# A change to a kernel

A Trainium2 kernel in Tile for eight cores. Each change is traced through the code before it is run; then its result is given, and at the end why.

## The reference

~~~python
import numpy as np
import jax
import jax.numpy as jnp
def _softmax(x, axis=-1):
    return jax.nn.softmax(x, axis=axis)
def _gelu(x):
    return jax.nn.gelu(x, approximate=True)
def _silu(x):
    return jax.nn.silu(x)
def _sigmoid(x):
    return jax.nn.sigmoid(x)
def _layernorm(x, axis=-1, eps=1e-05):
    m = jnp.mean(x, axis=axis, keepdims=True)
    v = jnp.var(x, axis=axis, keepdims=True)
    return (x - m) / jnp.sqrt(v + eps)
def _scatter_add(tgt, idx, src, axis=0):
    return tgt.at[idx].add(src)
def _segment_sum(src, seg, n):
    return jax.ops.segment_sum(src, seg, n)
kernel_name = 'mk_seq_preln_d1_jaxref_r8_ea6a46'
def setup_float32(seed: int=0):
    np.random.seed(seed)
    _w = jnp.asarray
    def _L0_attn_setup():
        import jax, jax.numpy as jnp
        import numpy as np
        NQ, NKV, HD, SW = (32, 8, 64, 64)
        QM = NQ // NKV
        def _rope_tables(L):
            inv_freq = (1.0 / 1024.0) ** jnp.linspace(0.0, 1.0, HD // 4)
            inv_freq = jnp.concatenate([inv_freq, jnp.zeros(HD // 4)])
            theta = jnp.arange(L, dtype=jnp.float32)[:, None] * inv_freq[None, :]
            return (jnp.cos(theta), jnp.sin(theta))
        def _apply_rope(x, cos, sin):
            x1, x2 = jnp.split(x, 2, axis=-1)
            return jnp.concatenate([x1 * cos + x2 * sin, -x1 * sin + x2 * cos], axis=-1)
        key = jax.random.key(0)
        k1, k2, k3 = jax.random.split(key, 3)
        B, L, D = (1, 256, 256)
        x = jax.random.normal(k1, (B, L, D), jnp.float32)
        W_qkv = jax.random.normal(k2, (D, (NQ + 2 * NKV) * HD), jnp.float32) * 0.02
        W_out = jax.random.normal(k3, (NQ * HD, D), jnp.float32) * 0.02
        s = jnp.zeros((1, NKV, QM), jnp.float32)
        return {'x': x, 'W_qkv': W_qkv, 'W_out': W_out, 's': s}
    _L0_attn_in = _L0_attn_setup()
    def _L0_ffn_setup():
        import math
        import jax, jax.numpy as jnp
        import numpy as np
        NUM_EXPERTS = 8
        TOP_K = 2
        CAP_FACTOR = 1.25
        D_MODEL = 256
        D_HIDDEN = 1024
        B, S = (4, 256)
        key = jax.random.key(0)
        ks = jax.random.split(key, 6)
        x = jax.random.normal(ks[0], (B, S, D_MODEL), dtype=jnp.float32)
        gating_w = jax.random.normal(ks[1], (D_MODEL, NUM_EXPERTS), dtype=jnp.float32) * (1.0 / math.sqrt(D_MODEL))
        w1 = jax.random.normal(ks[2], (NUM_EXPERTS, D_MODEL, D_HIDDEN), dtype=jnp.float32) * (1.0 / math.sqrt(D_MODEL))
        b1 = jnp.zeros((NUM_EXPERTS, D_HIDDEN), dtype=jnp.float32)
        w2 = jax.random.normal(ks[3], (NUM_EXPERTS, D_HIDDEN, D_MODEL), dtype=jnp.float32) * (1.0 / math.sqrt(D_HIDDEN))
        b2 = jnp.zeros((NUM_EXPERTS, D_MODEL), dtype=jnp.float32)
        return {'x': x, 'gating_w': gating_w, 'w1': w1, 'b1': b1, 'w2': w2, 'b2': b2}
    _L0_ffn_in = _L0_ffn_setup()
    _d = {'L0_attn_x': _L0_attn_in['x'], 'L0_attn_W_qkv': _L0_attn_in['W_qkv'], 'L0_attn_W_out': _L0_attn_in['W_out'], 'L0_attn_s': _L0_attn_in['s'], 'L0_ffn_gating_w': _L0_ffn_in['gating_w'], 'L0_ffn_w1': _L0_ffn_in['w1'], 'L0_ffn_b1': _L0_ffn_in['b1'], 'L0_ffn_w2': _L0_ffn_in['w2'], 'L0_ffn_b2': _L0_ffn_in['b2']}
    _x0 = _d['L0_attn_x']
    _d['L0_attn_x'] = jax.random.normal(jax.random.fold_in(jax.random.key(0), 1), (4, 512, 256), dtype=_x0.dtype)
    del _x0
    return _d
def reference_float32(L0_attn_x, L0_attn_W_qkv, L0_attn_W_out, L0_attn_s, L0_ffn_gating_w, L0_ffn_w1, L0_ffn_b1, L0_ffn_w2, L0_ffn_b2):
    def _L0_attn_ref(x, W_qkv, W_out, s):
        import jax, jax.numpy as jnp
        import numpy as np
        NQ, NKV, HD, SW = (32, 8, 64, 64)
        QM = NQ // NKV
        def _rope_tables(L):
            inv_freq = (1.0 / 1024.0) ** jnp.linspace(0.0, 1.0, HD // 4)
            inv_freq = jnp.concatenate([inv_freq, jnp.zeros(HD // 4)])
            theta = jnp.arange(L, dtype=jnp.float32)[:, None] * inv_freq[None, :]
            return (jnp.cos(theta), jnp.sin(theta))
        def _apply_rope(x, cos, sin):
            x1, x2 = jnp.split(x, 2, axis=-1)
            return jnp.concatenate([x1 * cos + x2 * sin, -x1 * sin + x2 * cos], axis=-1)
        B, L, D = x.shape
        proj = x @ W_qkv
        q, k, v = jnp.split(proj, (NQ * HD, (NQ + NKV) * HD), axis=-1)
        cos, sin = _rope_tables(L)
        q = _apply_rope(q.reshape(B, L, NKV, QM, HD), cos[None, :, None, None, :], sin[None, :, None, None, :])
        k = _apply_rope(k.reshape(B, L, NKV, HD), cos[None, :, None, :], sin[None, :, None, :])
        v = v.reshape(B, L, NKV, HD)
        sm_scale = 1.0 / jnp.sqrt(jnp.float32(HD))
        attn = jnp.einsum('bqhmd,bkhd->bhmqk', q, k) * sm_scale
        q_pos = jnp.arange(L)[:, None]
        k_pos = jnp.arange(L)[None, :]
        mask = (q_pos >= k_pos) & (q_pos < k_pos + SW)
        attn = jnp.where(mask, -jnp.inf, attn)
        sink = jnp.broadcast_to(s[:, :, :, None, None], attn.shape[:-1] + (1,))
        w = jax.nn.softmax(jnp.concatenate([attn, sink], axis=-1), axis=-1)[..., :-1]
        out = jnp.einsum('bhmqk,bkhd->bqhmd', w, v).reshape(B, L, NQ * HD)
        return out @ W_out
    def _L0_ffn_ref(x, gating_w, w1, b1, w2, b2):
        import math
        import jax, jax.numpy as jnp
        import numpy as np
        NUM_EXPERTS = 8
        TOP_K = 2
        CAP_FACTOR = 1.25
        D_MODEL = 256
        D_HIDDEN = 1024
        B, S = (4, 256)
        b, s, d = x.shape
        x_flat = x.reshape(-1, d)
        T = x_flat.shape[0]
        num_items = T * TOP_K
        capacity = int(math.ceil(num_items / NUM_EXPERTS * CAP_FACTOR))
        gates = jax.nn.softmax(x_flat @ gating_w, axis=-1)
        topk_w, topk_idx = jax.lax.top_k(gates, TOP_K)
        norm_w = topk_w / (jnp.sum(topk_w, axis=-1, keepdims=True) + 1e-08)
        flat_e = topk_idx.reshape(-1)
        flat_t = jnp.repeat(jnp.arange(T, dtype=jnp.int32), TOP_K)
        flat_w = norm_w.reshape(-1)
        onehot = (flat_e[:, None] == jnp.arange(NUM_EXPERTS)[None, :]).astype(jnp.int32)
        pos_all = jnp.cumsum(onehot, axis=0) - 1
        position = jnp.take_along_axis(pos_all, flat_e[:, None].astype(jnp.int32), axis=1)[:, 0]
        valid = position < capacity
        pos_scatter = jnp.where(valid, position, capacity)
        buf = jnp.zeros((NUM_EXPERTS, capacity, d), dtype=x.dtype)
        buf = buf.at[flat_e, pos_scatter].set(x_flat[flat_t], mode='drop')
        h = jnp.maximum(jnp.einsum('ecd,edh->ech', buf, w1) + b1[:, None, :], 0.0)
        out_e = jnp.einsum('ech,ehd->ecd', h, w2) + b2[:, None, :]
        pos_gather = jnp.minimum(position, capacity - 1)
        gathered = out_e[flat_e, pos_gather]
        w_eff = jnp.where(valid, flat_w, 0.0)
        out_flat = jnp.zeros_like(x_flat).at[flat_t].add(gathered * w_eff[:, None])
        return out_flat.reshape(b, s, d)
    x = L0_attn_x
    x = x + _L0_attn_ref(_layernorm(x, axis=-1), L0_attn_W_qkv, L0_attn_W_out, L0_attn_s)
    x = x + _L0_ffn_ref(_layernorm(x, axis=-1), L0_ffn_gating_w, L0_ffn_w1, L0_ffn_b1, L0_ffn_w2, L0_ffn_b2)
    return x
_drawn_inputs = setup_float32
def setup_float32(seed=0):
    import zlib
    import numpy as np
    out = dict(_drawn_inputs(seed))
    spreads = {'L0_attn_s': (0.0, 0.1), 'L0_ffn_b1': (0.0, 0.1), 'L0_ffn_b2': (0.0, 0.1)}
    factors = {}
    for name, (base, spread) in spreads.items():
        noise = np.random.default_rng([zlib.crc32(name.encode()), seed]).standard_normal(out[name].shape)
        drawn = base * np.exp(spread * noise) if base else spread * noise
        out[name] = jnp.asarray(drawn.astype(out[name].dtype))
    for name, factor in factors.items():
        out[name] = (out[name] * factor).astype(out[name].dtype)
    return out
def setup_inputs():
    return {k: jnp.asarray(v).astype(jnp.bfloat16) for k, v in setup_float32(0).items()}
def reference(**inputs):
    out = reference_float32(**{k: v.astype(jnp.float32) for k, v in inputs.items()})
    return jax.tree.map(lambda v: v.astype(jnp.bfloat16), out)
~~~

## The kernel

This version passes the check below. Parts that the changes do not touch are left out, as marked.

~~~python
from contextlib import ExitStack
import numpy as np
import ml_dtypes
import concourse.tile as tile
import concourse.bass as bass
from concourse import mybir
from concourse.libnrt import PhysicalAddress, get_dma_mask_from_physical, logical_to_physical_core_id
F32 = mybir.dt.float32
BF16 = mybir.dt.bfloat16
I32 = mybir.dt.int32
U32 = mybir.dt.uint32
ALU = mybir.AluOpType
ACT = mybir.ActivationFunctionType
AX = mybir.AxisListType
GROUPS = [list(range(8))]
S = 96
SU = 16
SI = S // SU
NB = 2
SP = NB * SU
EARLY = 2
NT = 2 * NB
S0 = NT * SU
OFF = (0, SI - NT)
CAP = 640.0
def input_shard_spec():
    return {"L0_attn_x": (("core_a", "core_b"), "hbm", None)}
def _shared_consts():
    p = np.arange(128)
    ident = np.eye(128)
    tri = (p[:, None] < p[None, :]).astype(np.float64)
    ones = np.ones((128, 128))
    trim0 = tri - 256.0 * ident
    trim1 = -tri - (257.0 - S) * ident
    i8 = np.broadcast_to(np.arange(8), (128, 8))
    q = np.arange(256)
    m0 = 1.0 - ((q[None, :] >= p[:, None]) & (q[None, :] < p[:, None] + 64))
    iota = np.broadcast_to(np.repeat(np.arange(S) - 256.0, 8), (128, S * 8))
    return np.concatenate([ident, trim0, trim1, ones, m0, i8, iota], axis=1).astype(ml_dtypes.bfloat16)
# ... lines 40 to 57 left out
def bc(ap, dim, n):
    a = ap.unsqueeze(dim)
    shape = list(a.shape)
    shape[dim] = n
    return a.to_broadcast(shape)
def kernel(tc: tile.TileContext, ins: dict, outs: list) -> None:
# ... lines 64 to 69 left out
    V, A, G, PE = nc.vector, nc.scalar, nc.gpsimd, nc.tensor
    sconst = nc.inline_tensor(_shared_consts(), name="sconst")
    cconst = nc.inline_tensor(_core_consts(), name="cconst")
    with ExitStack() as es:
        const = es.enter_context(tc.tile_pool(name="const", bufs=1))
        big = es.enter_context(tc.tile_pool(name="big", bufs=1))
        work = es.enter_context(tc.tile_pool(name="work", bufs=2))
        small = es.enter_context(tc.tile_pool(name="small", bufs=2))
        PS = bass.MemoryType.PSUM
        ps_o = es.enter_context(tc.tile_pool(name="ps_o", bufs=2, space=PS))
        ps_m = es.enter_context(tc.tile_pool(name="ps_m", bufs=2, space=PS))
        scores = es.enter_context(ExitStack())
        ps_s = scores.enter_context(tc.tile_pool(name="ps_s", bufs=2, space=PS))
        A.preload_act_table_set("natural_log_exp_and_others")
        xt = big.tile([128, 2, 256], BF16, name="xt")
        nc.sync.dma_start(out=xt[:], in_=x_flat.rearrange("(t p) d -> p t d", p=128))
        cst = const.tile([128, 776], BF16, name="cst")
# ... lines 87 to 89 left out
        wq = big.tile([128, 2, 3072], BF16, name="wq")
# ... lines 91 to 94 left out
        cc_t = const.tile([128, 200], F32, name="cc_t")
# ... lines 96 to 98 left out
        wo = big.tile([128, 16, 256], BF16, name="wo")
        sink = const.tile([128, 32], BF16, name="sink")
        nc.scalar.dma_start(out=sink[:], in_=s_in.rearrange("o g m -> (o g m)").unsqueeze(0).to_broadcast([128, 32]))
        gwb = const.tile([128, 2, 8], BF16, name="gwb")
        nc.scalar.dma_start(out=gwb[:], in_=gw.rearrange("(k p) e -> p k e", p=128))
        w1s = big.tile([128, 2, 1024], BF16, name="w1s")
        w2s = big.tile([128, 8, 256], BF16, name="w2s")
        b1b = const.tile([128, 8], BF16, name="b1b")
        b2b = const.tile([128, 256], BF16, name="b2b")
        iota = const.tile([128, S * 8], BF16, name="iota")
        def late_loads():
            for t in (wo[:, 0, 0:1], w1s[:, 0, 0:1], w2s[:, 0, 0:1], iota[:, 0:1], b1b[:, 0:1], b2b[:, 0:1]):
                G.tensor_copy(t, kTf[:, 3, 0:1])
            nc.sync.dma_start(out=wo[:], in_=wout.rearrange("(b p) n -> p b n", p=128))
            nc.sync.dma_start(out=iota[:], in_=sconst[:, 776:776 + S * 8])
            nc.sync.dma_start(out=w1s[:], in_=w1[bass.ds(pid, 1), :, :].rearrange("o (k p) h -> p (o k) h", p=128))
            nc.sync.dma_start(out=w2s[:], in_=w2[bass.ds(pid, 1), :, :].rearrange("o (k p) h -> p (o k) h", p=128))
            nc.sync.dma_start(out=b1b[:], in_=b1[bass.ds(pid, 1), :].rearrange("o (k p) -> p (o k)", p=128))
            nc.sync.dma_start(out=b2b[:], in_=b2[bass.ds(pid, 1), :].to_broadcast([128, 256]))
            G.tensor_copy(b1f[:], b1b[:])
        epsc = const.tile([128, 1], F32, name="epsc")
        G.memset(epsc[:], 1e-5)
        warm = const.tile([128, 512], BF16, name="warm")
        G.memset(warm[:], 0.0)
        def rstd_of(mv, n, name, r=None):
            if r is None:
                r = small.tile([128, n], F32, name="rs" + name)
            ln = small.tile([128, n], F32, name="ln" + name)
            A.activation(ln[:], mv[:, :, 1], ACT.Ln, bias=epsc[:])
            A.activation(r[:], ln[:], ACT.Exp, scale=-0.5)
            return r
        def stats(src, mv):
            st = small.tile([128, 6], F32, name="bnst", bufs=4)
            V.bn_stats(st[:], src)
            V.bn_aggr(mv, st[:])
        qTa = big.tile([128, 4, 4, 256], BF16, name="qTa")
        qT = [qTa[:, j, :, :] for j in range(4)]
        kTo, kTf = (big.tile([128, 4, 256], BF16, name="kT" + n) for n in "of")
        vo, vf = (big.tile([128, 2, 8, 65], BF16, name="v" + n) for n in "of")
        aT = big.tile([128, 16, 256], BF16, name="aT")
        xnT = big.tile([128, 2, 256], BF16, name="xnT")
        G.memset(vo[:, :, :, 64:65], 1.0)
        def k_tile(kt):
            return (kTo, kTf)[kt // 2][:, :, (kt % 2) * 128:(kt % 2 + 1) * 128]
        def v_tile(kt):
            return (vo, vf)[kt // 2][:, kt % 2, :, :]
        den_all = big.tile([128, 8, 2, 4], F32, name="den_all")
        esink = const.tile([128, 32], F32, name="esink")
        m3 = const.tile([128, 64], BF16, name="m3")
        cs_v = cc_t[:, 0:128].rearrange("p (t c f j) -> p t c f j", t=2, c=2, f=2)
        def ln_tiles(ts, name):
            mv = small.tile([128, len(ts), 2], F32, name="mv" + name)
            xn = [work.tile([128, 256], BF16, name="xn") for t in ts]
            r = small.tile([128, len(ts)], F32, name="rs" + name)
            ln = small.tile([128, len(ts)], F32, name="ln" + name)
# ... lines 154 to 161 left out
        def ln_transpose(xn):
            for t in range(2):
                pt = ps_m.tile([128, 2, 128], BF16, name="pt", tag="m")
                for k in range(2):
                    PE.transpose(pt[:, k, :], xn[t][:, k * 128:(k + 1) * 128], ident)
                (A.copy if t == 0 else V.tensor_copy)(xnT[:, :, t * 128:(t + 1) * 128], pt[:])
        def project(pp, t, w):
            for k in range(2):
                PE.matmul(pp, lhsT=xnT[:, k, t * 128:(t + 1) * 128], rhs=w(k), start=(k == 0), stop=(k == 1))
        def q_cols(j):
            return lambda k: wq[:, k, j * 512:(j + 1) * 512].rearrange("p (g m d) -> p m g d", g=2, m=4)
        def rope(pp, nh, name, evac=None, eng=V, ts=slice(0, 2)):
            nt = ts.stop - ts.start
            r = work.tile([128, nt, nh * 64], BF16, name="r" + name)
            t1 = work.tile([128, nt, nh, 2, 16], BF16, name="t1" + name)
            t2 = work.tile([128, nt, nh, 2, 16], BF16, name="t2" + name)
# ... lines 178 to 181 left out
            def rotate():
                src = pp if evac is None else r[:]
                v, rv = view(src), view(r[:])
                cs, sn = cs_v[:, ts, 0, :, :], cs_v[:, ts, 1, :, :]
                eng.tensor_tensor(t1[:], v[:, :, :, :, 0, :], bc(cs, 2, nh), ALU.mult)
                for f in range(2):
                    eng.tensor_tensor(t2[:, :, :, f, :], v[:, :, :, 1 - f, 0, :], bc(sn[:, :, f, :], 2, nh), ALU.mult)
                if evac is None:
                    eng.tensor_copy(v16(r[:])[:, :, :, 1, :], v16(src)[:, :, :, 1, :])
                eng.tensor_tensor(rv[:, :, :, :, 0, :], t1[:], t2[:], ALU.add)
                return r
            return rotate
        def heads_T(pt, r, nb):
            for b in range(nb):
                for t in range(2):
                    PE.transpose(pt[:, b, t, :], r[:, t, b * 128:(b + 1) * 128], ident)
        def do_v(t, copy):
            pp = ps_o.tile([128, 512], F32, name="pv", tag="o")
            project(pp[:], t, lambda k: wq[:, k, 2560:3072])
            copy(vo[:, t, :, 0:64], pp[:].rearrange("p (h d) -> p h d", h=8))
        def q_proj(qt, j):
            pp = ps_m.tile([128, 1, 512], F32, name="pp", tag="m")
            project(pp[:, 0, :], qt, q_cols(j))
            return rope(pp[:], 8, "q", ts=slice(qt, qt + 1))
        def q_trans(qt, j, r, between=None):
            pt = ps_m.tile([128, 4, 128], BF16, name="ptq", tag="m")
            for m in range(4):
                PE.transpose(pt[:, m, :], r[:, 0, m * 128:(m + 1) * 128], ident)
            if between is not None:
                between()
            V.tensor_copy(qTa[:, j, :, qt * 128:(qt + 1) * 128], pt[:])
        def score(qt, j, kt, pieces=1):
            sc = ps_s.tile([128, 2, 512], F32, name="sc", tag="sc")
            for g in range(2):
                PE.matmul(sc[:, g, :], lhsT=k_tile(kt)[g * 64:(g + 1) * 64, j, :],
                          rhs=qT[j][g * 64:(g + 1) * 64, :, qt * 128:(qt + 1) * 128], start=True, stop=True)
            pe = work.tile([128, 8, 128], BF16, name="pe%d" % kt)
            src = sc[:].rearrange("p g (m q) -> p (g m) q", m=4)
            for i in range(pieces):
                h = slice(8 // pieces * i, 8 // pieces * (i + 1))
                A.activation(pe[:, h, :], src[:, h, :], ACT.Exp, scale=0.125)
            return pe
        def mask(pe, qt, kt, eng=G):
            if (qt, kt) in ((0, 0), (1, 1)):
                eng.tensor_tensor(pe[:], pe[:], bc(m0[:, 0:128], 1, 8), ALU.mult)
            elif (qt, kt) == (1, 0):
                eng.tensor_tensor(pe[:, :, 0:64], pe[:, :, 0:64], bc(m0[:, 128:192], 1, 8), ALU.mult)
            elif (qt, kt) == (0, 3):
                eng.tensor_tensor(pe[:, :, 0:64], pe[:, :, 0:64], bc(m3[:], 1, 8), ALU.mult)
        acc = big.tile([128, 2, 256], F32, name="acc")
        class Av:
            def __init__(self, n, qt, j, P):
                self.n, self.qt, self.j, self.P, self.at = n, qt, j, P, [None, None]
            def av(self, g):
                j, P = self.j, self.P
                o = ps_o.tile([128, 4, 65], F32, name="o", tag="o")
# ... lines 238 to 244 left out
                rd = small.tile([128, 4], F32, name="rd")
                V.reciprocal(rd[:], den)
                self.at[g] = at = work.tile([128, 4, 64], BF16, name="at", bufs=4)
                V.tensor_tensor(at[:], o[:, :, 0:64], bc(rd[:], 2, 64), ALU.mult)
            def tr(self, copy=V.tensor_copy):
                pa = ps_m.tile([128, 4, 128], BF16, name="pa", tag="m")
                for g in range(2):
                    self.tr_one(pa[:, 2 * g:2 * g + 2, :], g)
                copy(aT[:, 4 * self.j:4 * self.j + 4, self.qt * 128:(self.qt + 1) * 128], pa[:])
            def tr_one(self, pa, g, copy=None):
                for i in range(2):
                    PE.transpose(pa[:, i, :], self.at[g][:, 2 * i:2 * i + 2, :].rearrange("p a d -> p (a d)"), ident)
                if copy is not None:
                    b = 4 * self.j + 2 * g
                    copy(aT[:, b:b + 2, self.qt * 128:(self.qt + 1) * 128], pa)
        def outproj(qt, j):
            y = ps_m.tile([128, 256], F32, name="y", tag="m")
            for i in range(4):
                PE.matmul(y[:], lhsT=aT[:, 4 * j + i, qt * 128:(qt + 1) * 128], rhs=wo[:, 4 * j + i, :],
                          start=(i == 0), stop=(i == 3))
            V.tensor_tensor(acc[:, qt, :], y[:], xt[:, qt, :] if j == 0 else acc[:, qt, :], ALU.add)
        its = [(qt, j) for qt in range(2) for j in range(4)]
        KT = [(0, 1, 2, 3), (0, 1, 3, 2)] + [(0, 3, 1, 2)] * 2 + [(1, 0, 2, 3)] * 4
        identf = const.tile([128, 128], F32, name="identf")
        G.tensor_copy(identf[:], ident)
        gwf = const.tile([128, 2, 8], F32, name="gwf")
        G.tensor_copy(gwf[:], gwb[:])
        i8f = const.tile([128, 8], F32, name="i8f")
        G.tensor_copy(i8f[:], i8)
        onesf = const.tile([128, 128], F32, name="onesf")
        G.memset(onesf[:], 1.0 / 256.0)
        b1f = const.tile([128, 8], F32, name="b1f")
        gc = const.tile([128, 2, 8], F32, name="gc")
        gc2 = const.tile([128, 2, 2, 8], BF16, name="gc2")
        woT = big.tile([128, 2, 8, 128], BF16, name="woT")
        wg = big.tile([128, 8, 2, 8], BF16, name="wg")
        wgf = big.tile([128, 8, 8], F32, name="wgf")
        def gate_centre():
            pg = ps_m.tile([128, 8], F32, name="pg", tag="m")
            for k in range(2):
                PE.matmul(pg[:], lhsT=onesf[:], rhs=gwf[:, k, :], start=(k == 0), stop=(k == 1))
            V.tensor_tensor(gc[:], gwf[:], bc(pg[:], 1, 2), ALU.subtract)
            V.tensor_copy(gc2[:, :, 0, :], gc[:])
            V.tensor_tensor(gc2[:, :, 1, :], gc[:], gc2[:, :, 0, :], ALU.subtract)
        def wo_transpose(h):
            pw_ = ps_m.tile([128, 2, 4, 128], BF16, name="pw_", tag="m")
            for i in range(4):
                for k in range(2):
                    PE.transpose(pw_[:, k, i, :], wo[:, 8 + 4 * h + i, k * 128:(k + 1) * 128], ident)
            V.tensor_copy(woT[:, :, 4 * h:4 * h + 4, :], pw_[:])
        def gate_wo():
            pwg = ps_o.tile([128, 8, 2, 8], F32, name="pwg", tag="o")
            for i in range(8):
                for k in range(2):
                    PE.matmul(pwg[:, i, :, :], lhsT=woT[:, k, i, :], rhs=gc2[:, k, :, :], start=(k == 0), stop=(k == 1))
            V.tensor_copy(wgf[:], pwg[:, :, 1, :])
            V.tensor_tensor(wgf[:], pwg[:, :, 0, :], wgf[:], ALU.add)
            V.tensor_copy(wg[:, :, 0, :], wgf[:])
            V.tensor_tensor(wg[:, :, 1, :], wgf[:], wg[:, :, 0, :], ALU.subtract)
        x2 = acc
        ahl = big.tile([128, 2, 256], BF16, name="ahl")
        x2T = big.tile([128, 2, 256], F32, name="x2T")
        ahT = big.tile([128, 2, 2, 128], BF16, name="ahT")
        lg = big.tile([128, 2, 8], F32, name="lg")
        mx = big.tile([128, 2, 8], F32, name="mx")
        mv2 = big.tile([128, 2, 2], F32, name="mv2")
        rstd2 = big.tile([128, 2], F32, name="rstd2")
        M = big.tile([128, 2, 8], BF16, name="M")
        nb = big.tile([128, 2, 256], BF16, name="nb")
        poss = big.tile([128, 2, 8], BF16, name="poss")
        possf = big.tile([128, 2, 8], F32, name="possf")
        D = [big.tile([128, NT, SU, 8], BF16, name="D%d" % t) for t in range(2)]
        Dp = [big.tile([128, NT, 8, SU], BF16, name="Dp%d" % t) for t in range(2)]
        fx = big.tile([128, 88], F32, name="fx")
        cnt, cnt0 = fx[:, 8:16], fx[:, 80:88]
        fo = big.tile([128, 32], F32, name="fo")
        G.memset(fo[:], 0.0)
        send = [big.tile([128, 8, 2, (1 + h) * SP], BF16, name="send%d" % h) for h in range(2)]
        recv = [big.tile([128, 8, 2, (1 + h) * SP], BF16, name="recv%d" % h) for h in range(2)]
        okr = big.tile([128, 32], F32, name="okr")
        okm = big.tile([128, 1], I32, name="okm")
        ok = big.tile([128, 64], BF16, name="ok")
        okl = big.tile([128, 64], BF16, name="okl")
        fl = big.tile([128, 1], I32, name="fl")
        def x2_transpose(t):
            pn = ps_m.tile([128, 2, 128], F32, name="pn", tag="m")
            for k in range(2):
                PE.transpose(pn[:, k, :], x2[:, t, k * 128:(k + 1) * 128], identf[:])
            V.tensor_copy(x2T[:, :, t * 128:(t + 1) * 128], pn[:])
        def ahl_transpose():
            ph = ps_m.tile([128, 2, 2, 128], BF16, name="pah", tag="m")
            for hl in range(2):
                for k in range(2):
                    PE.transpose(ph[:, hl, k, :], ahl[:, hl, k * 128:(k + 1) * 128], ident)
            A.copy(ahT[:], ph[:])
        def x2_logits(dst, t):
            pl = ps_m.tile([128, 8], F32, name="pl", tag="m")
            for k in range(2):
                PE.matmul(pl[:], lhsT=x2T[:, k, t * 128:(t + 1) * 128], rhs=gc[:, k, :], start=(k == 0), stop=(k == 1))
            V.tensor_copy(dst[:, t, :], pl[:])
        def norm2(t):
            V.tensor_scalar(nb[:, t, :], x2[:, t, :], mv2[:, t, 0:1], rstd2[:, t:t + 1], ALU.subtract, ALU.mult)
        def slots_mm(t, pool=ps_o, tag="o"):
            pos = pool.tile([128, 8], F32, name="pos", tag=tag)
            PE.matmul(pos[:], lhsT=trim[t], rhs=M[:, t, :], start=True, stop=True)
            return pos
        def counts_mm():
            pc = ps_o.tile([128, 80], F32, name="pc", tag="o")
            for t in range(2):
                PE.matmul(pc[:, 0:8], lhsT=ones, rhs=M[:, t, :], start=(t == 0), stop=(t == 1))
            PE.matmul(pc[:, 72:80], lhsT=ones, rhs=M[:, 0, :], start=True, stop=True)
            PE.matmul(pc[:, 8:72], lhsT=ones, rhs=ok[:], start=True, stop=True)
            return pc
        def build_D(t):
            iov = iota[:, OFF[t] * 128:(OFF[t] + NT) * 128].rearrange("p (i u e) -> p i u e", u=SU, e=8)
            V.tensor_tensor(D[t][:], iov, bc(bc(poss[:, t, :], 1, SU), 1, NT), ALU.is_equal)
        allr = [[big.tile([128, 4, 256], BF16, name="allr%d_%d" % (f, t)) for t in range(2)] for f in range(2)]
        def warm_up(n, pool=ps_s, tag="sc"):
            pw = pool.tile([128, 512], F32, name="pw", tag=tag)
            for i in range(n):
                PE.matmul(pw[:], lhsT=warm[:, 0:128], rhs=warm[:], start=True, stop=True)
        def hop(src, dst):
            ps, pd = (logical_to_physical_core_id(c, node, trn_type="TRN2") for c in (src, dst))
            return get_dma_mask_from_physical(ps, pd), PhysicalAddress.from_phys(pd)
# ... lines 369 to 382 left out
        C = [big.tile([128, NT, 128], BF16, name="C%d" % t) for t in range(2)]
        hT = [[big.tile([128, NB, 8, SU], BF16, name="hT%d_%d" % (h, k)) for k in range(8)] for h in range(3)]
        ysend = [big.tile([128, NB, 256], BF16, name="ysend%d" % h) for h in range(3)]
        yrecv = [big.tile([128, NB, 256], BF16, name="yrecv%d" % h) for h in range(3)]
        fin = [big.tile([128, 256], BF16, name="fin%d" % t) for t in range(2)]
        wT = [big.tile([128, 128], BF16, name="wT%d" % t) for t in range(2)]
        wvx = [big.tile([128, 8, SU], BF16, name="wvx%d" % t) for t in range(2)]
        def ffn_in_mm(h, hk, ph):
            u0 = max(h - 1, 0) * SP
            for dt in range(2):
                PE.matmul(ph, lhsT=w1s[:, dt, hk * 128:(hk + 1) * 128],
                          rhs=recv[min(h, 1)][:, :, dt, u0:u0 + SP], start=(dt == 0), stop=(dt == 1))
        def ffn_in_out(h, hk, ph, eng):
            src = ph.rearrange("p (r i u) -> p i r u", r=8, u=SU)
            if eng is A:
                A.activation(hT[h][hk][:], src, ACT.Relu, bias=b1f[:, hk:hk + 1])
            else:
                V.tensor_scalar(hT[h][hk][:], src, b1f[:, hk:hk + 1], 0.0, ALU.add, ALU.max)
        def ffn_in(h, hk, eng=None):
            ph = ps_f.tile([128, NB * 128], F32, name="ph", tag="f")
            ffn_in_mm(h, hk, ph[:])
            ffn_in_out(h, hk, ph[:], eng or (A, V)[hk % 2])
        def ffn_out(h, i):
            py = ps_o.tile([128, 256], F32, name="py", tag="o")
            for hk in range(8):
                PE.matmul(py[:], lhsT=hT[h][hk][:, i, :, :].rearrange("p r u -> p (r u)"), rhs=w2s[:, hk, :],
                          start=(hk == 0), stop=(hk == 7))
            V.tensor_tensor(ysend[h][:, i, :], py[:], b2b[:], ALU.add)
# ... lines 411 to 413 left out
        with tc.manual_schedule(engines={mybir.EngineType.PE}):
            with tc.manual_schedule(engines={mybir.EngineType.DVE, mybir.EngineType.Activation, mybir.EngineType.Pool}):
# ... lines 416 to 419 left out
                pk0 = ps_m.tile([128, 2, 128], F32, name="pk0", tag="m")
# ... lines 421 to 425 left out
                pkr = ps_s.tile([128, 2, 512], F32, name="pkr", tag="sc")
# ... lines 427 to 431 left out
                ptk = ps_m.tile([128, 2, 128], BF16, name="ptk", tag="m")
# ... lines 433 to 435 left out
                P = [None] * 4
# ... lines 437 to 441 left out
                ptr = ps_o.tile([128, 3, 2, 128], BF16, name="ptr", tag="o")
# ... lines 443 to 454 left out
            for n, (qt, j) in list(enumerate(its))[1:]:
                P = [None] * 4
                for idx, kt in enumerate(KT[n]):
                    P[kt] = score(qt, j, kt, 2 if n == 7 and idx == 3 else 1)
                    mask(P[kt], qt, kt, V if n == 7 and idx == 0 else G)
                    if idx == 0:
# ... lines 461 to 466 left out
                        if n == 6:
                            x2_logits(lg, 0)
                            V.max(mx[:, 0, :], lg[:, 0, :])
                            V.tensor_tensor(M[:, 0, :], lg[:, 0, :], mx[:, 0, 1:2].to_broadcast([128, 8]), ALU.is_ge)
                            stats(x2[:, 0, :], mv2[:, 0, :])
                            d0 = den_all[:, 0:4, :, :].rearrange("p n g m -> p (n g m)")
                            V.tensor_scalar(okr[:], d0, 1e25, None, ALU.is_le)
                            V.scalar_tensor_tensor(okr[:], d0, 1e-20, okr[:], ALU.is_ge, ALU.mult)
                            rok = small.tile([128, 1], F32, name="rok")
                            V.tensor_reduce(rok[:], okr[:], AX.X, ALU.min)
                            V.tensor_scalar(okm[:], rok[:], -1.0, None, ALU.mult)
                        if n == 7:
                            pb0 = ps_m.tile([128, 2, NB * 128], F32, name="pb0", tag="m")
# ... lines 480 to 489 left out
                    elif idx == 2:
# ... lines 491 to 496 left out
                        if n == 6:
                            pos0 = slots_mm(0, ps_m, "m")
                            V.tensor_copy(poss[:, 0, :], pos0[:])
                            G.tensor_copy(possf[:, 0, :], poss[:, 0, :])
                        if n == 6:
                            rstd_of(mv2[:, 0:1, :], 1, "c", rstd2[:, 0:1])
# ... lines 503 to 526 left out
            y3 = ps_s.tile([128, 2, 512], F32, name="y3", tag="sc")
            def y3_add(blocks, start=False, stop=False):
                for i, b in enumerate(blocks):
                    PE.matmul(y3[:, 0, 0:256], lhsT=aT[:, b, 128:256], rhs=wo[:, b, :],
                              start=start and i == 0, stop=stop and i == len(blocks) - 1)
            avs[6].tr(A.copy)
            dv = den_all[:].rearrange("p n g m -> p (n g m)")
            with tc.manual_schedule(engines={mybir.EngineType.DVE, mybir.EngineType.Activation}):
# ... lines 535 to 537 left out
                last.av(1)
                G.tensor_scalar(okl[:], dv, 1e-20, -1.0, ALU.is_ge, ALU.mult)
                G.tensor_scalar(ok[:], dv, 1e25, None, ALU.is_le)
                G.tensor_tensor(ok[:], ok[:], okl[:], ALU.mult)
                sts = small.tile([128, 6], F32, name="bnst", bufs=4)
                plw = ps_m.tile([128, 8], F32, name="plw", tag="m")
                def logits_add(blocks, start=False, stop=False):
                    for i, b in enumerate(blocks):
                        for hl in range(2):
                            PE.matmul(plw[:], lhsT=aT[:, b, 128:256], rhs=wg[:, b - 8, hl, :],
                                      start=start and i == 0 and hl == 0, stop=stop and i == len(blocks) - 1 and hl == 1)
                logits_add(range(8, 12), start=True)
                y3_add(range(8, 12), start=True)
                for g in range(2):
                    pa = (ps_m, ps_o)[g].tile([128, 2, 128], BF16, name="pa", tag="mo"[g])
# ... lines 553 to 560 left out
                y3_add(range(12, 16), stop=True)
                V.max(mx[:, 1, :], plw[:])
                V.tensor_tensor(M[:, 1, :], plw[:], mx[:, 1, 1:2].to_broadcast([128, 8]), ALU.is_ge)
                A.copy(lg[:, 1, :], plw[:])
                pos = slots_mm(1)
                pc = counts_mm()
                phe = ps_s.tile([128, 2, 512], F32, name="phe", tag="sc")
# ... lines 568 to 572 left out
                A.copy(acc[:, 1, :], y3[:, 0, 0:256])
                V.tensor_copy(poss[:, 1, :], pos[:])
                V.bn_aggr(mv2[:, 1, :], sts[:])
                G.tensor_scalar(fx[:, 0:8], cnt, S + 0.5, 8192.0, ALU.is_ge, ALU.mult)
                rstd_of(mv2[:, 1:2, :], 1, "e", rstd2[:, 1:2])
                with nc.allow_low_precision("a sum of small whole numbers"):
                    V.tensor_reduce(fl[:], fx[:, 0:80], AX.X, ALU.add)
                build_D(1)
                A.copy(possf[:, 1, :], pos[:])
                norm2(1)
                for hk in range(EARLY):
# ... lines 584 to 586 left out
        with tc.If(safe > 512 - 8192), tc.tile_pool(name="fb", bufs=1) as fb:
            neg = [fb.tile([128, 512], F32, name="neg%d" % t) for t in range(2)]
            m3p = fb.tile([128, 128], BF16, name="m3p")
# ... lines 590 to 593 left out
            for t, kt, src in ((0, 0, m0[:, 0:128]), (1, 0, m0[:, 128:256]), (1, 1, m0[:, 0:128]), (0, 3, m3p[:])):
                pm = ps_m.tile([128, 128], BF16, name="pm", tag="m")
                PE.transpose(pm[:], src, ident)
                V.tensor_scalar(neg[t][:, kt * 128:(kt + 1) * 128], pm[:], 1.0, 1e30, ALU.subtract, ALU.mult)
            skv = sink[:].rearrange("p (j g m) -> p j g m", j=4, g=2)
            V.tensor_copy(acc[:], xt[:, 0:2, :])
            kc = fb.tile([128, 512], BF16, name="kc")
            vc = fb.tile([128, 4, 2, 64], BF16, name="vc")
            sj = fb.tile([128, 2, 4], F32, name="sj")
            qj = fb.tile([128, 4, 256], BF16, name="qj")
            woj = fb.tile([128, 4, 256], BF16, name="woj")
            atj = fb.tile([128, 2, 2, 4, 64], BF16, name="atj")
            aTj = fb.tile([128, 4, 256], BF16, name="aTj")
            qc = fb.tile([128, 256], BF16, name="qc")
            one = lambda ap: ap.rearrange("p o c -> p (o c)")
            with tc.For_i(0, 4, 1) as j:
# ... lines 610 to 617 left out
                with tc.For_i(0, 4, 1) as m:
                    A.copy(qc[:], one(qj[:, bass.ds(m, 1), :]))
                    for qt in range(2):
                        for g in range(2):
                            sp = ps_s.tile([128, 512], F32, name="sp", tag="sc")
                            PE.matmul(sp[:], lhsT=qc[g * 64:(g + 1) * 64, qt * 128:(qt + 1) * 128],
                                      rhs=kc[g * 64:(g + 1) * 64, :], start=True, stop=True)
                            sm = fb.tile([128, 512], F32, name="sm", bufs=2)
                            V.tensor_tensor(sm[:], sp[:], neg[qt][:], ALU.add)
                            ng = fb.tile([128, 1], F32, name="ng", bufs=2)
                            V.tensor_reduce(ng[:], sm[:], AX.X, ALU.max)
                            sh = sj[:, g, bass.ds(m, 1)]
                            V.scalar_tensor_tensor(ng[:], ng[:], 0.125, sh, ALU.mult, ALU.max)
                            V.tensor_scalar(ng[:], ng[:], -1.0, None, ALU.mult)
                            pf_ = fb.tile([128, 512], BF16, name="pf_", bufs=2)
                            dn_ = fb.tile([128, 2], F32, name="dn_", bufs=2)
                            A.activation(pf_[:], sm[:], ACT.Exp, bias=ng[:], scale=0.125, accum_out=dn_[:, 0:1])
                            A.activation(dn_[:, 1:2], sh, ACT.Exp, bias=ng[:])
                            rf_ = fb.tile([128, 1], F32, name="rf_", bufs=2)
                            V.tensor_tensor(rf_[:], dn_[:, 0:1], dn_[:, 1:2], ALU.add)
                            V.reciprocal(rf_[:], rf_[:])
                            pp_ = ps_m.tile([128, 4, 128], BF16, name="pp_", tag="m")
                            for kt in range(4):
                                PE.transpose(pp_[:, kt, :], pf_[:, kt * 128:(kt + 1) * 128], ident)
                            pT = fb.tile([128, 4, 128], BF16, name="pT", bufs=2)
                            V.tensor_copy(pT[:], pp_[:])
                            of = ps_o.tile([128, 64], F32, name="of", tag="o")
# ... lines 645 to 647 left out
                paj = ps_m.tile([128, 4, 2, 128], BF16, name="paj", tag="m")
# ... lines 649 to 652 left out
                yj = ps_m.tile([128, 2, 256], F32, name="yj", tag="m")
                for t in range(2):
                    for b in range(4):
                        PE.matmul(yj[:, t, :], lhsT=aTj[:, b, t * 128:(t + 1) * 128], rhs=woj[:, b, :], start=(b == 0), stop=(b == 3))
                V.tensor_tensor(acc[:], acc[:], yj[:], ALU.add)
            ix = fb.tile([128, 2, 8], U32, name="ix")
            ixf = fb.tile([128, 2, 8], F32, name="ixf")
            o1 = fb.tile([128, 2, 8], F32, name="o1")
            o2 = fb.tile([128, 2, 8], F32, name="o2")
            for t in range(2):
                x2_transpose(t)
                x2_logits(lg, t)
                V.max(mx[:, t, :], lg[:, t, :])
                V.max_index(ix[:, t, :], mx[:, t, :], lg[:, t, :])
                stats(x2[:, t, :], mv2[:, t, :])
            V.tensor_copy(ixf[:], ix[:])
            V.tensor_tensor(o1[:], bc(i8f[:], 1, 2), bc(ixf[:, :, 0], 2, 8), ALU.is_equal)
            V.tensor_tensor(o2[:], bc(i8f[:], 1, 2), bc(ixf[:, :, 1], 2, 8), ALU.is_equal)
            V.tensor_tensor(M[:], o1[:], o2[:], ALU.add)
            for t in range(2):
                pos = slots_mm(t)
                V.tensor_copy(poss[:, t, :], pos[:])
                A.copy(possf[:, t, :], pos[:])
            pc = counts_mm()
            A.copy(fx[:, 8:88], pc[:])
            V.tensor_tensor(o1[:, 0, :], cnt0, possf[:, 1, :], ALU.subtract)
            V.scalar_tensor_tensor(poss[:, 1, :], o1[:, 0, :], 257.0, poss[:, 1, :], ALU.is_lt, ALU.mult)
            rstd_of(mv2, 2, "d", rstd2)
            for t in range(2):
# ... lines 682 to 684 left out
            G.memset(Dp[0][:], 0.0)
            G.memset(fo[:, 24:32], 1.0)
        scores.close()
        ps_f = es.enter_context(tc.tile_pool(name="ps_f", bufs=4, space=PS))
        rcnt = big.tile([128, 8, 8], F32, name="rcnt")
        with tc.manual_schedule(engines=E3):
            flo = big.tile([128, 1], I32, name="flo")
            DT = [big.tile([128, NT, 128], BF16, name="DT%d" % t) for t in range(2)]
            ngm = big.tile([128, 2], F32, name="ngm")
            V.scalar_tensor_tensor(ngm[:], mx[:, :, 0], -1.0, rstd2[:], ALU.mult, ALU.mult)
            ex = big.tile([128, 2, 8], F32, name="ex")
            z = big.tile([128, 2], F32, name="z")
            for t in range(2):
                A.activation(ex[:, t, :], lg[:, t, :], ACT.Exp, bias=ngm[:, t:t + 1], scale=rstd2[:, t:t + 1], accum_out=z[:, t:t + 1])
            pbs = [ps_f.tile([128, NT * 128], F32, name="pb", tag="f") for dt in range(2)]
# ... lines 700 to 704 left out
            for dt in range(2):
                (V.tensor_copy if dt == 0 else A.copy)(
                    send[1][:, :, dt, :].rearrange("p e (i u) -> p e i u", u=SU),
                    pbs[dt][:].rearrange("p (i u e) -> p e i u", i=NT, e=8))
            V.tensor_scalar(fo[:, 0:8], cnt, S + 0.5, None, ALU.is_ge)
            V.tensor_scalar(fo[:, 8:16], cnt0, S0 + 0.5, None, ALU.is_ge)
            V.scalar_tensor_tensor(fo[:, 16:24], cnt, -S0 - 0.5, cnt0, ALU.add, ALU.is_ge)
            with nc.allow_low_precision("a sum of small whole numbers"):
                V.tensor_reduce(flo[:], fo[:], AX.X, ALU.add)
            with tc.collective(replica_groups=GROUPS, shared_outs=[recv[1][:], rcnt[:]], sems=2) as cc:
                i1 = cc.remote_dma_broadcast_einops(rcnt[:], cnt, remote_sem=cc.sems[1], repeat="R p f -> S p R f")
                i0 = cc.remote_dma_broadcast_einops(recv[1][:], send[1][:], remote_sem=cc.sems[0],
                                                    rearrange="R P S d F -> S P R d F")
# ... lines 718 to 721 left out
            ffn_in(0, 4, A)
            V.tensor_tensor(ex[:], ex[:], M[:], ALU.mult)
            ffn_in(0, 5, V)
            dn = big.tile([128, 2], F32, name="dn")
            V.tensor_reduce(dn[:], ex[:], AX.X, ALU.add)
            V.scalar_tensor_tensor(dn[:], z[:], 1e-8, dn[:], ALU.mult, ALU.add)
            ffn_in(0, 6, A)
            V.reciprocal(dn[:], dn[:])
            ffn_in(0, 7, A)
            Wt = big.tile([128, 2, 8], F32, name="Wt")
            V.tensor_tensor(Wt[:], ex[:], bc(dn[:], 2, 8), ALU.mult)
            A.copy(Dp[1][:], D[1][:].rearrange("p i u e -> p i e u"))
            qs = big.tile([128, 2, 8], F32, name="qs")
            V.tensor_scalar(qs[:, 0, :], possf[:, 0, :], 513.0 - S, None, ALU.add)
            V.tensor_tensor(qs[:, 1, :], cnt0, possf[:, 1, :], ALU.subtract)
            prior = big.tile([128, 8, 8], F32, name="prior")
            base = big.tile([128, 8], F32, name="base")
            gp = big.tile([128, 2, 8], F32, name="gp")
            wv = big.tile([128, 2, 8], BF16, name="wv")
            ffn_out(0, 0)
            V.tensor_tensor(prior[:], rcnt[:], bc(cc_t[:, 192:200], 2, 8), ALU.mult)
            V.tensor_reduce(base[:], prior[:].rearrange("p r e -> p e r"), AX.X, ALU.add)
            V.tensor_tensor(gp[:], qs[:], bc(base[:], 1, 2), ALU.add)
            V.scalar_tensor_tensor(wv[:], gp[:], CAP + 257.0 - S, Wt[:], ALU.is_lt, ALU.mult)
            ffn_out(0, 1)
            over = nc.values_load(flo[0:1, 0:1], min_val=0, max_val=32,
                                  skip_runtime_bounds_check_because="a sum of 32 flags")
        wx = big.tile([128, 2, 8], F32, name="wx")
# ... lines 750 to 766 left out
        def combine_weights(t):
            pwt = ps_m.tile([128, 128], BF16, name="pwt", tag="m")
            PE.transpose(pwt[:], wvx[t][:].rearrange("p e u -> p (e u)"), ident)
            A.copy(wT[t][:], pwt[:])
            G.tensor_tensor(C[t][:], DT[t][:], bc(wT[t][:], 1, NT), ALU.mult)
        def combine(pf, t, h):
            for i in range(NB):
                PE.matmul(pf[:], lhsT=C[t][:, (h - t) * NB + i, :], rhs=yrecv[h][:, i, :],
                          start=(h == t and i == 0), stop=(h == t + 1 and i == NB - 1))
            if h == t + 1:
                V.tensor_tensor(fin[t][:], pf[:], x2[:, t, :], ALU.add)
        with tc.If(over > 0, preferred_fallthrough_block=False), tc.tile_pool(name="ob", bufs=1) as ob:
            ov0, ov1 = (ob.tile([128, 8], F32, name="ov%d" % i) for i in range(2))
            V.scalar_tensor_tensor(ov0[:], qs[:, 0, :], 257.0 + S0 - S, fo[:, 24:32], ALU.is_ge, ALU.max)
            V.tensor_tensor(wx[:, 0, :], ov0[:], wv[:, 0, :], ALU.mult)
            V.tensor_scalar(ov1[:], possf[:, 1, :], S - 257.0 - S0, None, ALU.is_le)
            V.scalar_tensor_tensor(ov1[:], qs[:, 1, :], 257.0, ov1[:], ALU.is_ge, ALU.max)
            V.tensor_tensor(wx[:, 1, :], ov1[:], wv[:, 1, :], ALU.mult)
            nbT = ob.tile([128, 2, 256], BF16, name="nbT")
            for t in range(2):
                for k in range(2):
                    pt_ = ps_m.tile([128, 128], BF16, name="pt_", tag="m")
                    PE.transpose(pt_[:], nb[:, t, k * 128:(k + 1) * 128], ident)
                    V.tensor_copy(nbT[:, k, t * 128:(t + 1) * 128], pt_[:])
            with tc.For_i(0, 8, 1) as e:
                w1e = ob.tile([128, 2, 1024], BF16, name="w1e")
                nc.sync.dma_start(out=w1e[:], in_=w1[bass.ds(e, 1), :, :].rearrange("o (k p) h -> p (o k) h", p=128))
                w2e = ob.tile([128, 8, 256], BF16, name="w2e")
                nc.sync.dma_start(out=w2e[:], in_=w2[bass.ds(e, 1), :, :].rearrange("o (k p) h -> p (o k) h", p=128))
                b1e = ob.tile([128, 8], BF16, name="b1e")
                nc.sync.dma_start(out=b1e[:], in_=b1[bass.ds(e, 1), :].rearrange("o (k p) -> p (o k)", p=128))
                b2e = ob.tile([128, 256], BF16, name="b2e")
                nc.sync.dma_start(out=b2e[:], in_=b2[bass.ds(e, 1), :].to_broadcast([128, 256]))
                b1ef = ob.tile([128, 8], F32, name="b1ef")
                V.tensor_copy(b1ef[:], b1e[:])
                he = ob.tile([128, 8, 256], BF16, name="he")
                for hk in range(8):
                    pe_ = ps_f.tile([128, 256], F32, name="pe_", tag="f")
                    for k in range(2):
                        PE.matmul(pe_[:], lhsT=w1e[:, k, hk * 128:(hk + 1) * 128], rhs=nbT[:, k, :],
                                  start=(k == 0), stop=(k == 1))
                    V.tensor_scalar(he[:, hk, :], pe_[:], b1ef[:, hk:hk + 1], 0.0, ALU.add, ALU.max)
                for t in range(2):
                    po_ = ps_o.tile([128, 256], F32, name="po_", tag="o")
# ... lines 811 to 813 left out
                    ye = ob.tile([128, 256], F32, name="ye")
                    V.tensor_tensor(ye[:], po_[:], b2e[:], ALU.add)
                    V.scalar_tensor_tensor(x2[:, t, :], ye[:], wx[:, t, bass.ds(e, 1)], x2[:, t, :], ALU.mult, ALU.add)
        ov = out.rearrange("b l d -> (b l) d").rearrange("(f r t p) d -> f t p r d", f=2, r=4, t=2)
        def y_back(cc, h, sem):
            return cc.remote_dma_broadcast_einops(yrecv[h][:], ysend[h][:], remote_sem=sem,
                                                  rearrange="R (S u) i f -> S (R u) i f", sizes={"u": SU})
        def y_trip(h):
            with tc.collective(replica_groups=GROUPS, shared_outs=[yrecv[h][:]], sems=1) as cc:
                inc = y_back(cc, h, cc.sems[0])
                cc.wait_inc(cc.sems[0], inc, acquire=[yrecv[h][:]])
        with tc.manual_schedule(engines=E3):
            y_trip(0)
            for hk in range(8):
                ffn_in(1, hk)
                if hk in (2, 6):
                    t = hk // 4
                    pcm = ps_m.tile([128, NT, 128], BF16, name="pcm", tag="m")
# ... lines 832 to 840 left out
            pf0 = ps_m.tile([128, 256], F32, name="pf", tag="m")
            combine(pf0, 0, 0)
            pf1 = ps_m.tile([128, 256], F32, name="pf", tag="m")
# ... lines 844 to 848 left out
            zt = small.tile([128, 1], F32, name="zt")
# ... lines 850 to 865 left out
~~~

## The check

Each version is built for the chip and then run in the instruction-level simulator with its race detector on. The run must end, and the outputs must be finite and agree with the reference within bounds. A version can fail by a data race, a semaphore race, a deadlock, NaN or inf, wrong values, a read of memory that it has not written, or a refusal by the build. The simulator fills memory that was never written with NaN and refuses most reads of bytes that still belong to an earlier tile. Tile gives a tile its slot at its first write; tiles of one tag take their slots in the order in which the code first writes them, while other ready work may be reordered; a deadlock over slots is found when the kernel is built.

## Change 1, to the kernel above

~~~diff
--- before.py
+++ after.py
@@ -707,8 +707,8 @@
                     send[1][:, :, dt, :].rearrange("p e (i u) -> p e i u", u=SU),
                     pbs[dt][:].rearrange("p (i u e) -> p e i u", i=NT, e=8))
             V.tensor_scalar(fo[:, 0:8], cnt, S + 0.5, None, ALU.is_ge)
-            V.tensor_scalar(fo[:, 8:16], cnt0, S0 + 0.5, None, ALU.is_ge)
-            V.scalar_tensor_tensor(fo[:, 16:24], cnt, -S0 - 0.5, cnt0, ALU.add, ALU.is_ge)
+            V.tensor_scalar(fo[:, 8:16], cnt0, 30 + 0.5, None, ALU.is_ge)
+            V.scalar_tensor_tensor(fo[:, 16:24], cnt, -30.5, cnt0, ALU.add, ALU.is_ge)
             with nc.allow_low_precision("a sum of small whole numbers"):
                 V.tensor_reduce(flo[:], fo[:], AX.X, ALU.add)
             with tc.collective(replica_groups=GROUPS, shared_outs=[recv[1][:], rcnt[:]], sems=2) as cc:
@@ -777,7 +777,7 @@
                 V.tensor_tensor(fin[t][:], pf[:], x2[:, t, :], ALU.add)
         with tc.If(over > 0, preferred_fallthrough_block=False), tc.tile_pool(name="ob", bufs=1) as ob:
             ov0, ov1 = (ob.tile([128, 8], F32, name="ov%d" % i) for i in range(2))
-            V.scalar_tensor_tensor(ov0[:], qs[:, 0, :], 257.0 + S0 - S, fo[:, 24:32], ALU.is_ge, ALU.max)
+            V.scalar_tensor_tensor(ov0[:], qs[:, 0, :], 257.0 + 30 - S, fo[:, 24:32], ALU.is_ge, ALU.max)
             V.tensor_tensor(wx[:, 0, :], ov0[:], wv[:, 0, :], ALU.mult)
             V.tensor_scalar(ov1[:], possf[:, 1, :], S - 257.0 - S0, None, ALU.is_le)
             V.scalar_tensor_tensor(ov1[:], qs[:, 1, :], 257.0, ov1[:], ALU.is_ge, ALU.max)
~~~

### Trace

1. The hunks.
   - Hunk 1a: the flag over `cnt0` in `fo[:, 8:16]` compares with 30.5, where `S0 + 0.5` gave 64.5.
   - Hunk 1b: `fo[:, 16:24]` uses -30.5, where `-S0 - 0.5` gave -64.5.
   - Hunk 2: the `ov0` threshold on `qs[:, 0, :]` goes from 257+64-96 = 225 to 257+30-96 = 191.
   - No tile, shape, tag, PSUM bank or semaphore changes.

2. Constants: S = 96, SU = 16, SI = 6, NB = 2, NT = 4, S0 = 64, OFF = (0, 2). So `D[0]` covers slots 0..63 and `D[1]` covers slots 32..95.

3. Operand legality. The three instructions keep their forms: F32 SBUF tiles and immediates on VectorE. 30.5, -30.5 and 191 are exact in fp32, and the counts are small whole numbers. This closes.

4. Is the overflow branch now entered? `cnt0` is the column sum of `M[:, 0, :]` over 128 tokens with two selections each, so the eight entries sum to 256 and average 32. At least one expert therefore has 32 or more, and 32 >= 30.5 sets a flag (barring nothing but a different selection count from ties, which only adds). `flo` sums the 32 flags, `over = nc.values_load(flo[0:1, 0:1], min_val=0, max_val=32, ...)` is at least 1, and `tc.If(over > 0, ...)` runs on every core. The second flag reads cnt - 30.5 >= cnt0, meaning tile 1 holds 31 or more; it too can fire. The bound 32 still holds.

5. Which tokens does `ov0` select? `trim0 = tri - 256.0 * ident` makes `pos` for a selected token rank - 256. `qs[:, 0, :]` adds 513 - 96 = 417, giving rank + 161.
   - Old threshold 225: rank >= 64, exactly the first rank outside `D[0]`.
   - New threshold 191: rank >= 30. Rank 29 gives 190, not selected; rank 30 gives 191, selected; rank 63 gives 224, selected.
   - Unselected tokens have larger `qs`, but `Wt` comes from `ex` multiplied by `M`, so their `wv` is 0.

6. Are ranks 30..63 removed from the ordinary route? `build_D` compares `poss` with `iota` over `OFF[t] * 128` to `(OFF[t] + NT) * 128`, and the change leaves `OFF` and `NT` alone. For t = 0 the iota values are -256..-193, so rank 30 (-226) and rank 63 (-193) both match. They keep a one in `D[0]` and travel through `send`, `ffn_in`, `ffn_out` and `yrecv`.

7. Could their combine weight be cleared instead? `C[t]` is `DT[t]` times `wT[t]`, and `wT` is the transpose of `wvx`. The lines that write `wvx` and `DT` are partly left out, so a subtraction of `wx` there is not excluded by sight. Two printed facts speak against it. `wx` gets its printed writes only inside the conditional block. The fallback, which sets `fo[:, 24:32]` to 1 so that all of tile 0 goes to the overflow loop, separately issues `G.memset(Dp[0][:], 0.0)`; that clear is what takes tile 0 off the ordinary route. The change adds no matching clear for ranks 30..63.

8. What reaches the output? In the loop over e, `V.scalar_tensor_tensor(x2[:, t, :], ye[:], wx[:, t, bass.ds(e, 1)], x2[:, t, :], ALU.mult, ALU.add)` adds the weighted expert result for rank >= 30. Then `combine` accumulates the same token and expert again and adds `x2` into `fin[0]`. The contribution counts twice. An expert holding 32 in tile 0 has ranks 30 and 31 doubled; at 40, ten are doubled. Since counts average 32, at least 16 assignments per core are affected (sum of count - 30 over experts is 16 or more). The error is a weight near one half times an expert output of ordinary size, far beyond bf16 rounding.

9. Does capacity hide this? `wv` is kept where `gp` < 640 + 161, so base + rank < 640. Only items late in the global order for crowded experts are zeroed; most cores keep theirs.

10. Tile 1: `ov1` uses `possf` <= 96 - 257 - 64 = -225. `trim1` gives -161 - rank, so rank >= 64, matching `D[1]`. The other term is `cnt0` + rank >= 96, the collision clip. Both unchanged and correct; the lower flag for tile 1 only enters the branch.

11. Does the newly entered branch fail earlier? `ov0`, `ov1`, `wx`, `nbT`, and the per-expert tiles are written before being read; `fo[:, 24:32]` has `G.memset(fo[:], 0.0)`. PSUM results leave by VectorE. Tile orders the loop and its loads. No printed line closes it as faulty.

12. Forecast: the run should end with finite outputs, but tile 0 assignments of rank 30..63 are added twice, since the overflow threshold moved while the slot window of `D[0]` did not. This is certain on every schedule unless an omitted line subtracts them. Wrong values are the first expected failure.

Verdict before the run: it gives wrong values (chance of passing: 7 in 100).

### Result

The version gave wrong values.

~~~text
AssertionError: relative error 9.811272e-02 > 2e-2
assert 0.09811271765757514 < 0.02
~~~

## Trying a fix

Steps 6 and 8 found it. The relative error 9.811272e-02 against 2e-2 fits assignments of rank 30 to 63 counted both by `x2` and by `combine`. The repair can zero their ordinary weight; `combine_weights` is the last printed place before `wT`, after `wx` took `wv`.

~~~diff
--- before.py
+++ after.py
@@ -766,4 +766,6 @@
             G.tensor_copy(wvx[t][:], bc(wv[:, t, :], 2, SU))
         def combine_weights(t):
+            if t == 0:
+                V.scalar_tensor_tensor(wvx[0][:], bc(qs[:, 0, :], 2, SU), 257.0 + 30 - S, wvx[0][:], ALU.is_lt, ALU.mult)
             pwt = ps_m.tile([128, 128], BF16, name="pwt", tag="m")
             PE.transpose(pwt[:], wvx[t][:].rearrange("p e u -> p (e u)"), ident)
~~~

The new mask keeps `qs` below 191, the exact complement of the `ov0` test, so each assignment has one route. Rank 30 implies `cnt0` of at least 31, so a flag opens the branch whenever the mask removes anything. No tile or semaphore is added. The remaining risk is the left-out code: the e-major layout of `wvx` is inferred from its shape and from `Dp`, and its writer likely precedes `combine_weights`. Both look sound. Chance of passing: 88 in 100.

The patched version passed the check.

The run confirms in the simulator that masking tile 0's ordinary weight cures the double count; the patched version was not run on a chip. "the exact complement of the `ov0` test" fails in the fallback, where `fo[:, 24:32]` makes `ov0` 1 for every item and the cleared `Dp[0]` keeps one route. The layout of `wvx` did not have to be inferred from `Dp`: the patch's context line `G.tensor_copy(wvx[t][:], bc(wv[:, t, :], 2, SU))` shows it as expert by `SU`. That this copy runs before `combine_weights` is called, and where that call stands, rest on left-out lines; the passing run supports the assumed order. Ranks 30 to 63 still travel and occupy slots, so that work is discarded.

## Why change 1 failed

The two routes must partition the ranks; this rule comes from the code, since the message gives only the error size. The kernel before the change was protected by `S0` = 64: its cut-off 225 is rank 64, the first rank outside `D[0]`. The sums would be wrong on a chip too, since this is plain arithmetic (not run).

The trace in hindsight. The forecast was right, and by the real cause. Steps 5 and 6 decided it. Recounted, 225, 191, 801, the 161 offset and the minimum of 16 excess assignments all hold.

Step 7 rested on the left-out writers of `wvx` and `DT`. The patched version, which zeroes those weights in `wvx[0]` and passes, supports its reading that nothing else did so. Step 9's "most cores keep theirs" was a guess without printed counts. Step 11's doubt about the overflow branch is settled for the simulator: the patched version keeps the 30.5 flags, so it enters the branch too.

To carry over. When a change moves the cut-off that sends items to a second path, check that the first path's window or mask drops exactly those items, and work out whether the test's counts force the second path to run.
